# A change to a kernel

A Trainium2 kernel in raw Bass. Each change is traced through the code before it is run; then its result is given, and at the end why.

## The inputs

From the reference program:

~~~python
kernel_name = 'mk_adj_resnorm_d4_adj_r2_0bdf18'
~~~

The reference program's inputs, by name, type and shape:

~~~text
x: float32 [64, 128, 256]
adj: float32 [64, 128, 128]
nodemask: float32 [64, 128]
L0_gnn_W: float32 [256, 512]
L1_gnn_Wv: float32 [256, 256]
L1_gnn_bv: float32 [256]
L1_gnn_aw: float32 [512, 1]
L1_gnn_ab: float32 [1]
L1_gnn_Wk: float32 [3, 256, 256]
L1_gnn_bk: float32 [3, 256]
L2_gnn_Wqk: float32 [256, 512]
L2_gnn_Wv: float32 [256, 256]
L3_gnn_W_qk: float32 [128, 256]
L3_gnn_W_v: float32 [256, 256]
~~~

## The kernel

This version passes the check below. Parts that the changes do not touch are left out, as marked.

~~~python
from contextlib import ExitStack
import concourse.bass as bass
from concourse import mybir
F32 = mybir.dt.float32
F16 = mybir.dt.float16
ALU = mybir.AluOpType
ACT = mybir.ActivationFunctionType
AX_X = mybir.AxisListType.X
P = 128
G = 64
D = 256
C = D // P
ATT = 64
U = 8
QUAD = 4
SCALE = 64.0
PROD = SCALE * SCALE
DEG_EPS = 1e-6
ROW_EPS = 1e-12
LN_EPS = 1e-5
SLOPE = 0.2
N_LOADS = 12
BIAS_STEP = 7
PREP_ACT = 14
PREP_DVE = 27
QUEUE = 2
class Item:
    def __init__(self, index, pos):
        self.index, self.pos = index, pos
    def ring(self, depth):
        return self.pos % depth
    def count(self, back=0):
        return self.index + (1 - back)
class Step:
    def __init__(self, index, pos):
        self.index, self.pos = index, pos
    def item(self, offset):
        if isinstance(self.index, int) and not 0 <= self.index + offset < G:
            return None
        return Item(self.index + offset, (self.pos + offset) % U)
def run_steps(eng, lead, lag, body, first=1):
    first = max(first, -(-lag // U))
    last = (G - lead) // U
    for t in range(-lead, first * U):
        body(Step(t, t % U))
    with eng.Fori(first, last) as o:
        for v in range(U):
            body(Step(o * U + v, v))
    for t in range(last * U, G + lag):
        body(Step(t, t % U))
def wait(eng, sem, count):
    if isinstance(count, int) and count <= 0:
        return
    eng.wait_ge(sem, count)
def gnn_stack(nc, x_in, adj_in, mask_in, w0_in, wv1_in, bv1_in, aw1_in, ab1_in, wk1_in, bk1_in,
              wqk2_in, wv2_in, wqk3_in, wv3_in, out):
    with ExitStack() as ctx:
        def sb(name, shape, dt=F32):
            return ctx.enter_context(nc.sbuf_tensor(name, shape, dt))
        def sem(name):
            return ctx.enter_context(nc.semaphore(name))
# ... lines 62 to 76 left out
        score_c = sb("score_c", [P, 1])
        ident = sb("ident", [P, P])
        ident16 = sb("ident16", [P, P], F16)
# ... lines 80 to 82 left out
        def staged(words):
            a = used[0]
            used[0] += 2 * words
            assert used[0] <= G * 2 * P
            return stage[:, a:a + 2 * words].bitcast(F32)
# ... lines 88 to 98 left out
        def ring_of(layer, shape, dt=F32):
            size = 2 // (1 if dt == F32 else 2)
            for n in shape:
                size *= n
            at = taken[layer]
            taken[layer] += size
            flat = shared[:, at:at + size]
            flat = flat.bitcast(F32) if dt == F32 else flat
            names = "abc"[:len(shape)]
            sizes = dict(zip(names[1:], shape[1:]))
            return flat.rearrange(f"p ({' '.join(names)}) -> p {' '.join(names)}", **sizes)
# ... lines 110 to 128 left out
        lk = ring_of(1, [2, P])
# ... lines 130 to 132 left out
        rsum = sb("rsum", [P, 2, 1])
        rinv = sb("rinv", [P, 2, 1])
        tr = ring_of(1, [2, 2, P], F16)
        tr_t = ring_of(1, [2, 2, P], F16)
        yh = ring_of(1, [2, 2, D], F16)
        zh = ring_of(1, [2, 2, D], F16)
        hr = ring_of(1, [2, D])
# ... lines 140 to 145 left out
        pexp = ring_of(2, [2, P])[0:QUAD]
        psums = sb("psums", [QUAD, 2, 1])
        pinv = sb("pinv", [QUAD, 2, 1])
        prow = ring_of(2, [2, P])[0:QUAD]
# ... lines 150 to 152 left out
        bst = sb("bst", [P, 8, 6])
# ... lines 154 to 157 left out
        bank = [ctx.enter_context(nc.psum_tensor(f"bank{i}", [P, 512], F32)) for i in range(8)]
        bank16 = [b[:].bitcast(F16) for b in bank]
# ... lines 160 to 167 left out
        prep_dve = sem("prep_dve")
# ... lines 169 to 186 left out
        xwb_done = sem("xwb_done")
        xwa_done = sem("xwa_done")
        u_done = sem("u_done")
        lk_done = sem("lk_done")
# ... lines 191 to 193 left out
        rinv_done = sem("rinv_done")
        thi_done = sem("thi_done")
        tlo_done = sem("tlo_done")
        trt_done = sem("trt_done")
        tt_done = sem("tt_done")
        yhi_done = sem("yhi_done")
        ylo_done = sem("ylo_done")
        ty_done = sem("ty_done")
        zhi_done = sem("zhi_done")
        zlo_done = sem("zlo_done")
        tz_done = sem("tz_done")
        relu_done = sem("relu_done")
# ... lines 206 to 215 left out
        pexp_done = [None, None, sem("pexp_done2"), sem("pexp_done3")]
        pinv_done = [None, None, sem("pinv_done2"), sem("pinv_done3")]
        prow_done = [None, None, sem("prow_done2"), sem("prow_done3")]
# ... lines 219 to 221 left out
        res_done = [sem(f"res_done{n}") for n in range(4)]
        stats_done = [sem(f"stats_done{n}") for n in range(4)]
# ... lines 224 to 229 left out
        RES_LAG = [1, 1, 6, 6]
        NORM_LAG = [r + 6 for r in RES_LAG]
        block = ctx.enter_context(nc.Block())
        @block.sync
        def _(sp):
            def load(q, i):
                sp.dma_start(adj[:, bass.ds(q * QUAD, QUAD), :],
                             adj_in[bass.ds(q * QUAD, QUAD)].rearrange("g n m -> n g m"))\
                    .then_inc(a_loaded[i], 16)
                sp.dma_start(x[:, bass.ds(q * QUAD, QUAD), :],
                             x_in[bass.ds(q * QUAD, QUAD)].rearrange("g n d -> n g d"))\
                    .then_inc(x_loaded[i], 16)
            for i in range(QUEUE):
                load(i, i)
            with sp.Fori(1, G // QUAD // QUEUE) as r:
                for i in range(QUEUE):
                    sp.wait_ge(a_loaded[i], 16 * r)
                    sp.wait_ge(x_loaded[i], 16 * r)
                    load(r * QUEUE + i, i)
            with sp.Fori(0, G // 2) as h:
                sp.wait_ge(norm_done[3], 2 * h + 2)
                sp.dma_start(out[bass.ds(h * 2, 2)].rearrange("g n d -> n g d"),
                             x[:, bass.ds(h * 2, 2), :]).then_inc(stored, 16)
            sp.wait_ge(stored, 16 * (G // 2))
        @block.gpsimd
        def _(pool):
            nc.gpsimd.memset(ident[:], 0.0).then_inc(ident_ready, 1)
            nc.gpsimd.memset(ident16[:], 0.0).then_inc(ident_ready, 1)
            pool.wait_ge(ident_ready, 2)
            for m in (ident, ident16):
                nc.gpsimd.affine_select(out=m[:], in_=m[:], compare_op=ALU.not_equal, fill=1.0, base=0,
                                        pattern=[[-1, P]], channel_multiplier=1).then_inc(ident_ready, 1)
            nc.gpsimd.memset(minus_half[:], -0.5).then_inc(pool_ready, 1)
            pool.wait_ge(pool_ready, 1)
            nc.gpsimd.tensor_tensor(rstd[:, 0, :], minus_half[:], minus_half[:], ALU.mult).then_inc(pool_ready, 1)
            pool.wait_ge(pool_ready, 2)
            def inverse_root(n, g):
                if g is None or g.pos % QUAD != QUAD - 1:
                    return
                r = g.ring(8) // QUAD
                wait(pool, veps_done[n], g.count())
                if n and isinstance(g.index, int) and g.index < U:
                    pool.wait_ge(norm_done[n - 1], G)
                wait(pool, norm_done[n], g.count(8))
                nc.gpsimd.tensor_tensor(rstd[:, r, :], veps[:, r, :], minus_half[:], ALU.pow)\
                    .then_inc(rstd_done[n], QUAD)
            def step0(s):
                if g := s.item(3):
                    if g.pos % QUAD == 0:
                        pool.wait_ge(x_loaded[g.pos // QUAD], (g.index - g.pos) * 2 + 16)
                    wait(pool, tr0_done, g.count(2))
                    nc.gpsimd.tensor_copy(x_fixed[:, g.ring(2), :], x[:, g.index, :])\
                        .then_inc(x_fixed_done, 1)
                inverse_root(0, s.item(-RES_LAG[0] - 1))
            run_steps(pool, 3, RES_LAG[0] + 1, step0, first=2)
            for n in (1, 2, 3):
                def step(s, n=n):
                    if g := s.item(3):
                        wait(pool, hi_done[n], g.count())
                        wait(pool, (trx_done if n == 1 else ax_done if n == 2 else trx_done)[n], g.count(4))
                        nc.gpsimd.tensor_tensor(lo[:, g.ring(4), :], x[:, g.index, :], hi[:, g.ring(4), :],
                                                ALU.subtract).then_inc(lo_done[n], 1)
                    inverse_root(n, s.item(-RES_LAG[n] - 1))
                run_steps(pool, 3, RES_LAG[n] + 1, step, first=2)
        @block.scalar
        def _(act):
            act.dma_start(w0_nat, w0_in.rearrange("(c p) f -> p c f", p=P)).then_inc(w0_loaded, 16)
            act.dma_start(mask_nat[0:G, :], mask_in).then_inc(w0_loaded, 16)
            loads = [
                (rows[:, 0:2 * D], aw1_in.rearrange("(a n) -> a n", a=1)),
# ... lines 300 to 312 left out
            act.wait_ge(prep_pe, 1)
            nc.scalar.activation(w0[:, 0, :], bank[0][:], ACT.Copy).then_inc(prep_act, 1)
            nc.scalar.activation(w0[:, 1, :], bank[1][:], ACT.Copy).then_inc(prep_act, 1)
            nc.scalar.activation(mask_t[:], bank[7][:, 0:G], ACT.Copy).then_inc(prep_act, 1)
            act.wait_ge(prep_pe, 2)
            nc.scalar.activation(wqk2_t[:, 0:2, :].rearrange("p a d -> p (a d)"), bank[2][:], ACT.Copy)\
# ... lines 319 to 322 left out
            nc.scalar.activation(w3_f[:, :, 0:P], bank[5][:, 0:C * P].rearrange("p (c e) -> p c e", c=C),
                                 ACT.Copy).then_inc(prep_act, 1)
            nc.scalar.activation(w3_f[:, :, P:3 * P], bank[6][:].rearrange("p (c e) -> p c e", c=C),
                                 ACT.Copy).then_inc(prep_act, 1)
            act.wait_ge(prep_pe, 4)
            nc.scalar.activation(w2_f[:, :, 0:D], bank[4][:].rearrange("p (c e) -> p c e", c=C),
                                 ACT.Copy).then_inc(prep_act, 1)
            act.wait_ge(prep_pe, 5)
            nc.scalar.activation(bcast[:, 0:2 * D], bank[0][:], ACT.Copy).then_inc(prep_act, 1)
            nc.scalar.activation(bcast[:, 2 * D:4 * D], bank[1][:], ACT.Copy).then_inc(prep_act, 1)
            nc.scalar.activation(bsum[:, 3:4], bank[2][:, 0:1], ACT.Copy).then_inc(prep_act, 1)
            act.wait_ge(w_loaded, 16 * N_LOADS)
            nc.scalar.activation(w1[0][:, :, 0:3 * D], wk_f.rearrange("p c k f -> p c (k f)"), ACT.Copy,
                                 scale=SCALE).then_inc(prep_act, 1)
            act.wait_ge(prep_act, 8)
            nc.scalar.activation(w2[0][:], w2_f, ACT.Copy, scale=SCALE).then_inc(prep_act, 1)
            nc.scalar.activation(w3[0][:], w3_f, ACT.Copy, scale=SCALE).then_inc(prep_act, 1)
            act.wait_ge(prep_act, PREP_ACT)
            act.wait_ge(prep_dve, PREP_DVE)
            def step0(s):
                if g := s.item(2):
                    wait(act, tr0_done, g.count())
                    wait(act, ay_done, g.count(4))
                    nc.scalar.activation(xa[:, g.ring(4), :], bank[g.ring(2)][:, 0:D + P], ACT.Copy)\
                        .then_inc(xa_done, 1)
                    nc.scalar.activation(an_t[:, g.index, 0, :], bank[g.ring(2)][:, D:D + P], ACT.Copy)
                    nc.scalar.activation(am_t[:, g.index, 0, :], bank[g.ring(2)][:, D:D + P], ACT.Copy,
                                         scale=mask_t[:, bass.ds(g.index, 1)]).then_inc(ahi_done, 1)
                if g := s.item(0):
                    wait(act, xw0_done, g.count())
                    nc.scalar.activation(y0[:, g.ring(4), :], bank[2 + g.ring(4)][:, D:2 * D], ACT.Copy,
                                         scale=1.0 / SCALE).then_inc(y0_done, 1)
            run_steps(act, 2, 0, step0)
            def split_hi(n, g):
                wait(act, norm_done[n - 1], g.count())
                wait(act, (trx_done if n != 2 else ax_done)[n], g.count(4))
                if n > 1 and isinstance(g.index, int) and g.index < 4:
                    act.wait_ge((trx_done if n != 3 else ax_done)[n - 1], G)
                nc.scalar.activation(hi[:, g.ring(4), :], x[:, g.index, :], ACT.Copy).then_inc(hi_done[n], 1)
            def save_xt(n, g, last_reader, depth=8):
                wait(act, trx_done[n], g.count())
                wait(act, last_reader[n], g.count(depth))
                if n > 1 and isinstance(g.index, int) and g.index < depth:
                    act.wait_ge(last_reader[n - 1], G)
                nc.scalar.activation(xt[:, g.ring(8), :, :].rearrange("p c n -> p (c n)"),
                                     bank16[g.ring(2)][:, 0:4 * P], ACT.Copy).then_inc(xt_done[n], 1)
            def step1(s):
                if g := s.item(-1):
                    wait(act, tz_done, g.count())
                    wait(act, res_done[1], g.count(2))
                    nc.scalar.activation(hr[:, g.ring(2), :], bank[4 + g.ring(2)][:, 0:D], ACT.Relu,
                                         scale=1.0 / SCALE).then_inc(relu_done, 1)
                if g := s.item(3):
                    split_hi(1, g)
                if g := s.item(0):
                    wait(act, trt_done, g.count())
                    wait(act, tz_done, g.count(2))
                    nc.scalar.activation(tr_t[:, g.ring(2), :, :].rearrange("p h n -> p (h n)"),
                                         bank16[6 + g.ring(2)][:, 0:2 * P], ACT.Copy).then_inc(tt_done, 1)
                if g := s.item(2):
                    save_xt(1, g, xt_last)
                if g := s.item(0):
                    wait(act, ty_done, g.count())
                    nc.scalar.activation(zh[:, g.ring(2), 0, :], bank[4 + g.ring(2)][:, D:2 * D], ACT.Copy,
                                         scale=1.0 / SCALE).then_inc(zhi_done, 1)
                if g := s.item(1):
                    wait(act, lk_done, g.count())
                    wait(act, alpha_done, g.count(2))
                    nc.scalar.activation(ex[:, g.ring(2), :], lk[:, g.ring(2), :], ACT.Exp,
                                         scale=1.0 / PROD).then_inc(ex_done, 1)
                    wait(act, ty_done, g.count(2))
                    nc.scalar.activation(yh[:, g.ring(2), 0, :], bank[2 + g.ring(2)][:, 0:D], ACT.Copy,
                                         scale=1.0 / SCALE).then_inc(yhi_done, 1)
            run_steps(act, 3, 1, step1)
            def softmax_exp(n, g):
                r = g.ring(8) // QUAD
                wait(act, nmax_done[n], g.count())
                wait(act, pback[n], g.count(8))
                if n == 3 and isinstance(g.index, int) and g.index < U:
                    act.wait_ge(pback[2], G)
                nc.scalar.activation(pexp[:, r, :], bank[7][0:QUAD, 0:P], ACT.Exp, bias=nmax[:, r, :],
                                     accum_out=psums[:, r, :]).then_inc(pexp_done[n], QUAD)
            def step2(s):
                if g := s.item(3):
# ... lines 407 to 409 left out
                if g := s.item(1):
                    wait(act, qx_done[2], g.count())
                    wait(act, dot_done[2], g.count(2))
                    if isinstance(g.index, int) and g.index < 2:
                        act.wait_ge(res_done[1], G)
                    nc.scalar.activation(hr[:, g.ring(2), :], bank[2 + g.ring(2)][:, 0:D], ACT.Copy)\
                        .then_inc(q_saved[2], 1)
# ... lines 417 to 419 left out
            def step3(s):
# ... lines 421 to 424 left out
                if g := s.item(1):
# ... lines 426 to 429 left out
                    nc.scalar.activation(kh[:, g.ring(2), 0, :], bank[2 + g.ring(2)][:, ATT:2 * ATT], ACT.Copy,
                                         scale=1.0 / SCALE).then_inc(khi_done, 1)
                if (g := s.item(-1)) and g.pos % QUAD == QUAD - 1:
                    softmax_exp(3, g)
            run_steps(act, 3, 1, step3, first=2)
        @block.vector
        def _(dve):
            done = [0]
            def prep(ins):
                done[0] += 1
                ins.then_inc(prep_dve, 1)
                dve.wait_ge(prep_dve, done[0])
            v = nc.vector
            prep(v.memset(ones1[:], 1.0))
# ... lines 444 to 473 left out
            prep(v.scalar_tensor_tensor(out=w1[1][:, :, 0:3 * D], in0=wk_f.rearrange("p c k f -> p c (k f)"),
                                        scalar=SCALE, in1=w1[0][:, :, 0:3 * D], op0=ALU.mult, op1=ALU.subtract))
            prep(v.scalar_tensor_tensor(out=w2[1][:], in0=w2_f, scalar=SCALE, in1=w2[0][:],
                                        op0=ALU.mult, op1=ALU.subtract))
            prep(v.scalar_tensor_tensor(out=w3[1][:], in0=w3_f, scalar=SCALE, in1=w3[0][:],
                                        op0=ALU.mult, op1=ALU.subtract))
            assert done[0] == PREP_DVE, done
            def norm_tail(n, s):
                r_lag = RES_LAG[n]
                scale2 = 1.0 if n == 0 else PROD
                to = 1.0 / PROD if n < 3 else 1.0
                if g := s.item(-r_lag - 1):
                    dve.wait_ge(prep_dve, PREP_DVE)
                    wait(dve, stats_done[n], g.count())
                    v.bn_aggr(mv[:, g.ring(8) // QUAD, g.ring(QUAD), :], bst[:, g.ring(8), :])\
                        .then_inc(aggr_done[n], 1)
                    if g.pos % QUAD == QUAD - 1:
                        r = g.ring(8) // QUAD
                        wait(dve, aggr_done[n], g.count())
                        v.tensor_scalar(veps[:, r, :], mv[:, r, :, 1], scale2 * LN_EPS, to, ALU.add, ALU.mult)\
                            .then_inc(veps_done[n], QUAD)
                if g := s.item(-r_lag):
                    dve.wait_ge(prep_dve, PREP_DVE)
                    wait(dve, res_done[n], g.count())
                    v.bn_stats(bst[:, g.ring(8), :], x[:, g.index, :]).then_inc(stats_done[n], 1)
                if (g := s.item(-r_lag - 2)) and g.pos % QUAD == QUAD - 1:
                    r = g.ring(8) // QUAD
                    wait(dve, rstd_done[n], g.count())
                    v.scalar_tensor_tensor(out=nb[:, r, :], in0=mv[:, r, :, 0], scalar=-1.0,
                                           in1=rstd[:, r, :], op0=ALU.mult, op1=ALU.mult)\
                        .then_inc(nb_done[n], QUAD)
                if g := s.item(-NORM_LAG[n]):
                    r, k = g.ring(8) // QUAD, g.ring(QUAD)
                    wait(dve, nb_done[n], g.count(-(QUAD - 1 - k)))
                    v.tensor_scalar(x[:, g.index, :], x[:, g.index, :], rstd[:, r, k:k + 1],
                                    nb[:, r, k:k + 1], ALU.mult, ALU.add).then_inc(norm_done[n], 1)
            def step0(s):
                if g := s.item(-1):
                    wait(dve, ay_done, g.count())
                    v.scalar_tensor_tensor(out=x[:, g.index, :], in0=bank[2 + g.ring(4)][:, 0:D], scalar=0.0,
                                           in1=x[:, g.index, :], op0=ALU.max, op1=ALU.add)\
                        .then_inc(res_done[0], 1)
                norm_tail(0, s)
                if (g := s.item(4)) and g.pos % QUAD == 0:
                    r = g.pos // QUAD
                    cols = bass.ds(g.index, QUAD)
                    dve.wait_ge(a_loaded[r], (g.index - g.pos) * 2 + 16)
                    v.tensor_reduce(dg[:, r, :], adj[:, cols, :], AX_X, ALU.add).then_inc(deg_done, QUAD)
                    wait(dve, deg_done, g.count(1 - QUAD))
                    v.tensor_scalar(deg_m[:, cols], dg[:, r, :], DEG_EPS, None, ALU.max)\
                        .then_inc(degm_done, QUAD)
                    wait(dve, degm_done, g.count(1 - QUAD))
                    v.reciprocal(rdeg[:, r, :], deg_m[:, cols]).then_inc(rdeg_done, QUAD)
                if g := s.item(3):
                    r, k = g.pos // QUAD, g.pos % QUAD
                    wait(dve, rdeg_done, g.count(k + 1 - QUAD))
                    wait(dve, tr0_done, g.count(4))
                    v.tensor_scalar(an[:, g.ring(4), :], adj[:, g.index, :], rdeg[:, r, k:k + 1], SCALE,
                                    ALU.mult, ALU.mult).then_inc(an_done, 1)
                if g := s.item(2):
                    wait(dve, ahi_done, g.count())
                    a_t = bank[g.ring(2)][:, D:D + P]
                    v.tensor_tensor(an_t[:, g.index, 1, :], a_t, an_t[:, g.index, 0, :], ALU.subtract)
                    v.scalar_tensor_tensor(out=am_t[:, g.index, 1, :], in0=a_t,
                                           scalar=mask_t[:, bass.ds(g.index, 1)], in1=am_t[:, g.index, 0, :],
                                           op0=ALU.mult, op1=ALU.subtract).then_inc(alo_done, 1)
            run_steps(dve, 4, NORM_LAG[0], step0)
            def step1(s):
                if g := s.item(-1):
                    wait(dve, relu_done, g.count())
                    v.tensor_tensor(x[:, g.index, :], x[:, g.index, :], hr[:, g.ring(2), :], ALU.add)\
                        .then_inc(res_done[1], 1)
                norm_tail(1, s)
                if g := s.item(1):
                    xwb = bank[2 + g.ring(2)]
                    wait(dve, xwb_done, g.count())
                    v.tensor_scalar(u[:, g.ring(2), :], xwb[:, D + 2:D + 2 + P], xwb[:, D:D + 1],
                                    score_c[:, 0:1], ALU.add, ALU.add).then_inc(u_done, 1)
                    wait(dve, u_done, g.count())
                    v.scalar_tensor_tensor(out=lk[:, g.ring(2), :], in0=u[:, g.ring(2), :], scalar=SLOPE,
                                           in1=u[:, g.ring(2), :], op0=ALU.mult, op1=ALU.max)\
                        .then_inc(lk_done, 1)
                if g := s.item(0):
                    wait(dve, zhi_done, g.count())
                    v.scalar_tensor_tensor(out=zh[:, g.ring(2), 1, :], in0=bank[4 + g.ring(2)][:, D:2 * D],
                                           scalar=1.0 / SCALE, in1=zh[:, g.ring(2), 0, :],
                                           op0=ALU.mult, op1=ALU.subtract).then_inc(zlo_done, 1)
                if g := s.item(1):
                    r = g.ring(2)
                    wait(dve, ex_done, g.count())
                    v.scalar_tensor_tensor(out=alpha[:, r, :], in0=adj[:, g.index, :], scalar=1.0,
                                           in1=ex[:, r, :], op0=ALU.mult, op1=ALU.mult,
                                           accum_out=asum[:, r, :]).then_inc(alpha_done, 1)
                    wait(dve, yhi_done, g.count())
                    v.scalar_tensor_tensor(out=yh[:, r, 1, :], in0=bank[2 + r][:, 0:D], scalar=1.0 / SCALE,
                                           in1=yh[:, r, 0, :], op0=ALU.mult, op1=ALU.subtract)\
                        .then_inc(ylo_done, 1)
                    wait(dve, alpha_done, g.count())
                    v.tensor_scalar(rsum[:, r, :], asum[:, r, :], ROW_EPS, 1.0 / SCALE, ALU.add, ALU.mult)\
                        .then_inc(rsum_done, 1)
                    wait(dve, rsum_done, g.count())
                    v.reciprocal(rinv[:, r, :], rsum[:, r, :]).then_inc(rinv_done, 1)
                    wait(dve, rinv_done, g.count())
                    v.tensor_scalar(tr[:, r, 0, :], alpha[:, r, :], rinv[:, r, :], None, ALU.mult)\
                        .then_inc(thi_done, 1)
                    wait(dve, thi_done, g.count())
                    v.scalar_tensor_tensor(out=tr[:, r, 1, :], in0=alpha[:, r, :], scalar=rinv[:, r, :],
                                           in1=tr[:, r, 0, :], op0=ALU.mult, op1=ALU.subtract)\
                        .then_inc(tlo_done, 1)
            run_steps(dve, 1, NORM_LAG[1], step1)
            v.tensor_scalar(logit_d[:], deg_m[:], 1.0 / (8 * PROD * PROD), None, ALU.mult)\
                .then_inc(coef_done, 1)
            v.scalar_tensor_tensor(out=logit_c[:], in0=deg_m[:], scalar=1.0 / (16 * PROD * PROD),
                                   in1=mask_t[:], op0=ALU.mult, op1=ALU.mult).then_inc(coef_done, 1)
            dve.wait_ge(coef_done, 2)
            def gate_steps(n, width, s):
                if (g := s.item(-3)) and g.pos % QUAD == QUAD - 1:
                    r = g.ring(8) // QUAD
                    wait(dve, pback[n], g.count())
                    v.tensor_copy(pcol[:, r, :], bank[7][:, P:P + QUAD]).then_inc(pcol_done[n], QUAD)
                if g := s.item(-RES_LAG[n]):
                    r, k = g.ring(8) // QUAD, g.ring(QUAD)
                    wait(dve, v_done[n], g.count())
                    wait(dve, pcol_done[n], g.count(k + 1 - QUAD))
                    v.scalar_tensor_tensor(out=x[:, g.index, :], in0=bank[4 + g.ring(2)][:, 0:D],
                                           scalar=pcol[:, r, k:k + 1], in1=x[:, g.index, :],
                                           op0=ALU.mult, op1=ALU.add).then_inc(res_done[n], 1)
                norm_tail(n, s)
                if (g := s.item(-1)) and g.pos % QUAD == QUAD - 1:
                    r = g.ring(8) // QUAD
                    wait(dve, turned[n], g.count())
                    v.tensor_reduce(pmax[:, r, :], bank[7][0:QUAD, 0:P], AX_X, ALU.max)\
                        .then_inc(pmax_done[n], QUAD)
                    wait(dve, pmax_done[n], g.count())
                    v.tensor_scalar(nmax[:, r, :], pmax[:, r, :], -1.0, None, ALU.mult)\
                        .then_inc(nmax_done[n], QUAD)
                if n == 3 and (g := s.item(1)):
                    wait(dve, khi_done, g.count())
                    v.scalar_tensor_tensor(out=kh[:, g.ring(2), 1, :], in0=bank[2 + g.ring(2)][:, ATT:2 * ATT],
                                           scalar=1.0 / SCALE, in1=kh[:, g.ring(2), 0, :],
                                           op0=ALU.mult, op1=ALU.subtract).then_inc(klo_done, 1)
                if g := s.item(0):
                    r, k = g.ring(8) // QUAD, g.ring(QUAD)
                    wait(dve, ax_done[n], g.count())
                    wait(dve, q_saved[n], g.count())
                    v.scalar_tensor_tensor(out=junk[:, g.ring(2), 0:width],
                                           in0=bank[2 + g.ring(2)][:, D:D + width], scalar=1.0,
                                           in1=(hr if n == 2 else qs)[:, g.ring(2), :],
                                           op0=ALU.mult, op1=ALU.mult, accum_out=dots[:, r, k:k + 1])\
                        .then_inc(dot_done[n], 1)
                    if k == QUAD - 1:
                        wait(dve, dot_done[n], g.count())
                        v.tensor_tensor(logits[:, r, :], dots[:, r, :],
                                        (logit_c if n == 2 else logit_d)[:, bass.ds(g.index - k, QUAD)],
                                        ALU.mult).then_inc(logit_done[n], QUAD)
                if (g := s.item(-2)) and g.pos % QUAD == QUAD - 1:
                    r = g.ring(8) // QUAD
                    wait(dve, pexp_done[n], g.count())
                    v.reciprocal(pinv[:, r, :], psums[:, r, :]).then_inc(pinv_done[n], QUAD)
                    wait(dve, pinv_done[n], g.count())
                    v.tensor_scalar(prow[:, r, :], pexp[:, r, :], pinv[:, r, :], 1.0 / SCALE,
                                    ALU.mult, ALU.mult).then_inc(prow_done[n], QUAD)
            run_steps(dve, 0, NORM_LAG[2], lambda s: gate_steps(2, D, s))
            run_steps(dve, 1, NORM_LAG[3], lambda s: gate_steps(3, ATT, s))
        @block.tensor
        def _(pe):
            pe.wait_ge(ident_ready, 4)
            pe.wait_ge(w0_loaded, 32)
            for c in range(C):
                for half in range(2):
                    for o in range(2):
                        at = half * D + o * P
                        nc.tensor.transpose(bank[c][:, at:at + P],
                                            w0_nat[:, o, half * D + c * P:half * D + (c + 1) * P], ident[:])
            nc.tensor.transpose(bank[7][:, 0:G], mask_nat[0:G, :], ident[0:G, 0:G]).then_inc(prep_pe, 1)
            pe.wait_ge(w_loaded, 16 * N_LOADS)
            for a in range(4):
# ... lines 651 to 667 left out
            t.then_inc(prep_pe, 1)
            pe.wait_ge(prep_dve, BIAS_STEP)
            nc.tensor.matmul(bank[0][:], ones_row[:], rows[:, 0:2 * D], start=True, stop=True)
            nc.tensor.matmul(bank[1][:], ones_row[:], rows[:, 2 * D:4 * D], start=True, stop=True)
            nc.tensor.matmul(bank[2][:, 0:2], ones_row[:], rows[:, 4 * D:4 * D + 2], start=True, stop=True)\
                .then_inc(prep_pe, 1)
            pe.wait_ge(prep_act, 11)
            def split_product(dst, left, right, first, last=True):
                for n, (a, b) in enumerate(((0, 0), (0, 1), (1, 0))):
                    m = nc.tensor.matmul(dst, left(a), right(b), start=first and n == 0, stop=last and n == 2,
                                         skip_group_check=True)
                return m
            def step0(s):
                if g := s.item(2):
                    wait(pe, x_fixed_done, g.count())
                    wait(pe, an_done, g.count())
                    wait(pe, alo_done, g.count(2))
                    b = bank[g.ring(2)]
                    for c in range(C):
                        nc.tensor.transpose(b[:, c * P:(c + 1) * P], x_fixed[:, g.ring(2), c * P:(c + 1) * P],
                                            ident[:])
                    nc.tensor.transpose(b[:, D:D + P], an[:, g.ring(4), :], ident[:]).then_inc(tr0_done, 1)
                if g := s.item(1):
                    wait(pe, xa_done, g.count())
                    wait(pe, res_done[0], g.count(4))
                    for c in range(C):
                        m = nc.tensor.matmul(bank[2 + g.ring(4)][:], xa[:, g.ring(4), c * P:(c + 1) * P],
                                             w0[:, c, :], start=(c == 0), stop=False, skip_group_check=True)
                    m.then_inc(xw0_done, 1)
                if g := s.item(0):
                    wait(pe, y0_done, g.count())
                    nc.tensor.matmul(bank[2 + g.ring(4)][:, 0:D], xa[:, g.ring(4), D:D + P], y0[:, g.ring(4), :],
                                     start=False, stop=True, skip_group_check=True).then_inc(ay_done, 1)
            run_steps(pe, 2, 0, step0)
            def turn_x(n, g):
                wait(pe, lo_done[n], g.count())
                wait(pe, xt_done[n], g.count(2))
                for h, part in enumerate((hi, lo)):
                    for c in range(C):
                        at = (2 * h + c) * P
                        t = nc.tensor.transpose(bank16[g.ring(2)][:, at:at + P],
                                                part[:, g.ring(4), c * P:(c + 1) * P], ident16[:])
                t.then_inc(trx_done[n], 1)
            def times_x(dst, g, w, a, b, first):
                for c in range(C):
                    m = split_product(dst, lambda h: xt[:, g.ring(8), 2 * h + c, :],
                                      lambda h: w[h][:, c, a:b], first and c == 0, c == C - 1)
                return m
            def step1(s):
                if g := s.item(1):
                    b = bank[2 + g.ring(2)]
                    wait(pe, xt_done[1], g.count())
                    wait(pe, ylo_done, g.count(2))
                    times_x(b[:, 0:D + 2], g, w1, 2 * D, 3 * D + 2, True)
                    for c in range(C):
                        m = split_product(b[:, D + 2:D + 2 + P], lambda h: vj[h][:, c, :],
                                          lambda h: xt[:, g.ring(8), 2 * h + c, :], False, c == C - 1)
                    m.then_inc(xwb_done, 1)
                if g := s.item(0):
                    wait(pe, tlo_done, g.count())
                    wait(pe, tt_done, g.count(2))
                    for h in range(2):
                        t = nc.tensor.transpose(bank16[6 + g.ring(2)][:, h * P:(h + 1) * P],
                                                tr[:, g.ring(2), h, :], ident16[:])
                    t.then_inc(trt_done, 1)
                if g := s.item(2):
                    turn_x(1, g)
                if g := s.item(0):
                    wait(pe, tt_done, g.count())
                    wait(pe, ylo_done, g.count())
                    split_product(bank[4 + g.ring(2)][:, D:2 * D], lambda h: tr_t[:, g.ring(2), h, :],
                                  lambda h: yh[:, g.ring(2), h, :], False).then_inc(ty_done, 1)
                if g := s.item(1):
                    b = bank[4 + g.ring(2)]
                    wait(pe, relu_done, g.count(2))
                    times_x(b[:], g, w1, 0, 2 * D, True)
                    nc.tensor.matmul(b[:, 0:D], ones1[:], bias1[:], start=False, stop=False,
                                     skip_group_check=True).then_inc(xwa_done, 1)
                if g := s.item(0):
                    wait(pe, zlo_done, g.count())
                    split_product(bank[4 + g.ring(2)][:, 0:D], lambda h: tr_t[:, g.ring(2), h, :],
                                  lambda h: zh[:, g.ring(2), h, :], False).then_inc(tz_done, 1)
            pe.wait_ge(alo_done, G)
            pe.wait_ge(res_done[0], G)
            run_steps(pe, 2, 0, step1)
            def gate_steps(n, s):
                if g := s.item(0):
                    b = bank[2 + g.ring(2)]
                    wait(pe, q_saved[n], g.count())
                    if n == 2:
                        split_product(b[:, D:2 * D], lambda h: am_t[:, g.index, h, :],
                                      lambda h: (hi, lo)[h][:, g.ring(4), :], False).then_inc(ax_done[2], 1)
                    else:
                        wait(pe, klo_done, g.count())
                        split_product(b[:, D:D + ATT], lambda h: an_t[:, g.index, h, :],
                                      lambda h: kh[:, g.ring(2), h, :], False).then_inc(ax_done[3], 1)
                if g := s.item(2):
                    turn_x(n, g)
                if g := s.item(1):
                    wait(pe, xt_done[n], g.count())
                    wait(pe, dot_done[n], g.count(2))
                    width = D if n == 2 else 2 * ATT
                    times_x(bank[2 + g.ring(2)][:, 0:width], g, w2 if n == 2 else w3, 0, width, True)\
                        .then_inc(qx_done[n], 1)
                if (g := s.item(-1)) and g.pos % QUAD == QUAD - 1:
                    wait(pe, logit_done[n], g.count())
                    wait(pe, pcol_done[n], g.count(4))
                    nc.tensor.matmul(bank[7][0:QUAD, 0:P], logits[:, g.ring(8) // QUAD, :], ident[:],
                                     start=True, stop=True).then_inc(turned[n], QUAD)
                if (g := s.item(-2)) and g.pos % QUAD == QUAD - 1:
                    wait(pe, prow_done[n], g.count())
                    nc.tensor.matmul(bank[7][:, P:P + QUAD], prow[:, g.ring(8) // QUAD, :],
                                     ident[0:QUAD, 0:QUAD], start=True, stop=True).then_inc(pback[n], QUAD)
                if g := s.item(1 - RES_LAG[n]):
                    wait(pe, res_done[n], g.count(2))
                    a = D if n == 2 else P
                    times_x(bank[4 + g.ring(2)][:, 0:D], g, w2 if n == 2 else w3, a, a + D, True)\
                        .then_inc(v_done[n], 1)
            pe.wait_ge(xt_done[1], G)
            pe.wait_ge(ylo_done, G)
            pe.wait_ge(relu_done, G)
            pe.wait_ge(tt_done, G)
            run_steps(pe, 2, RES_LAG[2] - 1, lambda s: gate_steps(2, s))
            pe.wait_ge(xt_done[2], G)
            pe.wait_ge(dot_done[2], G)
            pe.wait_ge(res_done[2], G)
            pe.wait_ge(pcol_done[2], G)
            run_steps(pe, 2, RES_LAG[3] - 1, lambda s: gate_steps(3, s))
_INPUTS = ["x", "adj", "nodemask", "L0_gnn_W", "L1_gnn_Wv", "L1_gnn_bv", "L1_gnn_aw", "L1_gnn_ab",
           "L1_gnn_Wk", "L1_gnn_bk", "L2_gnn_Wqk", "L2_gnn_Wv", "L3_gnn_W_qk", "L3_gnn_W_v"]
def kernel(**inputs):
# ... lines 799 to 803 left out
    for name in _INPUTS:
# ... lines 805 to 808 left out
        args.append(nc.dram_tensor(f"in_{name}", a.shape, mybir.dt.from_np(a.dtype), kind="ExternalInput").ap())
    out = nc.dram_tensor("out_x", (G, P, D), F32, kind="ExternalOutput").ap()
# ... lines 811 to 814 left out
~~~

## The check

Each version is built for the chip and then run in the instruction-level simulator with its race detector on. The run must end, and the outputs must be finite and agree with the reference within bounds. A version can fail by a data race, a semaphore race, a deadlock, NaN or inf, wrong values, a read of memory that it has not written, or a refusal by the build. The simulator fills memory that was never written with NaN and refuses most reads of bytes that still belong to an earlier tile.

## Change 1, to the kernel above

~~~diff
--- before.py
+++ after.py
@@ -283,14 +283,15 @@
                 inverse_root(0, s.item(-RES_LAG[0] - 1))
             run_steps(pool, 3, RES_LAG[0] + 1, step0, first=2)
             for n in (1, 2, 3):
-                def step(s, n=n):
-                    if g := s.item(3):
+                lead = 4 if n == 1 else 3
+                def step(s, n=n, lead=lead):
+                    if g := s.item(lead):
                         wait(pool, hi_done[n], g.count())
                         wait(pool, (trx_done if n == 1 else ax_done if n == 2 else trx_done)[n], g.count(4))
                         nc.gpsimd.tensor_tensor(lo[:, g.ring(4), :], x[:, g.index, :], hi[:, g.ring(4), :],
                                                 ALU.subtract).then_inc(lo_done[n], 1)
                     inverse_root(n, s.item(-RES_LAG[n] - 1))
-                run_steps(pool, 3, RES_LAG[n] + 1, step, first=2)
+                run_steps(pool, lead, RES_LAG[n] + 1, step, first=2)
         @block.scalar
         def _(act):
             act.dma_start(w0_nat, w0_in.rearrange("(c p) f -> p c f", p=P)).then_inc(w0_loaded, 16)
@@ -372,28 +373,29 @@
                     wait(act, res_done[1], g.count(2))
                     nc.scalar.activation(hr[:, g.ring(2), :], bank[4 + g.ring(2)][:, 0:D], ACT.Relu,
                                          scale=1.0 / SCALE).then_inc(relu_done, 1)
-                if g := s.item(3):
-                    split_hi(1, g)
                 if g := s.item(0):
                     wait(act, trt_done, g.count())
                     wait(act, tz_done, g.count(2))
                     nc.scalar.activation(tr_t[:, g.ring(2), :, :].rearrange("p h n -> p (h n)"),
                                          bank16[6 + g.ring(2)][:, 0:2 * P], ACT.Copy).then_inc(tt_done, 1)
-                if g := s.item(2):
+                if g := s.item(3):
                     save_xt(1, g, xt_last)
+                if g := s.item(4):
+                    split_hi(1, g)
                 if g := s.item(0):
                     wait(act, ty_done, g.count())
                     nc.scalar.activation(zh[:, g.ring(2), 0, :], bank[4 + g.ring(2)][:, D:2 * D], ACT.Copy,
                                          scale=1.0 / SCALE).then_inc(zhi_done, 1)
-                if g := s.item(1):
+                if g := s.item(2):
+                    wait(act, u_done, g.count())
+                    wait(act, ty_done, g.count(2))
+                    nc.scalar.activation(yh[:, g.ring(2), 0, :], bank[2 + g.ring(2)][:, 0:D], ACT.Copy,
+                                         scale=1.0 / SCALE).then_inc(yhi_done, 1)
                     wait(act, lk_done, g.count())
                     wait(act, alpha_done, g.count(2))
                     nc.scalar.activation(ex[:, g.ring(2), :], lk[:, g.ring(2), :], ACT.Exp,
                                          scale=1.0 / PROD).then_inc(ex_done, 1)
-                    wait(act, ty_done, g.count(2))
-                    nc.scalar.activation(yh[:, g.ring(2), 0, :], bank[2 + g.ring(2)][:, 0:D], ACT.Copy,
-                                         scale=1.0 / SCALE).then_inc(yhi_done, 1)
-            run_steps(act, 3, 1, step1)
+            run_steps(act, 4, 1, step1)
             def softmax_exp(n, g):
                 r = g.ring(8) // QUAD
                 wait(act, nmax_done[n], g.count())
@@ -478,11 +480,15 @@
             prep(v.scalar_tensor_tensor(out=w3[1][:], in0=w3_f, scalar=SCALE, in1=w3[0][:],
                                         op0=ALU.mult, op1=ALU.subtract))
             assert done[0] == PREP_DVE, done
-            def norm_tail(n, s):
-                r_lag = RES_LAG[n]
+            def norm_stats(n, s):
+                if g := s.item(-RES_LAG[n]):
+                    dve.wait_ge(prep_dve, PREP_DVE)
+                    wait(dve, res_done[n], g.count())
+                    v.bn_stats(bst[:, g.ring(8), :], x[:, g.index, :]).then_inc(stats_done[n], 1)
+            def norm_aggr(n, s):
                 scale2 = 1.0 if n == 0 else PROD
                 to = 1.0 / PROD if n < 3 else 1.0
-                if g := s.item(-r_lag - 1):
+                if g := s.item(-RES_LAG[n] - 1):
                     dve.wait_ge(prep_dve, PREP_DVE)
                     wait(dve, stats_done[n], g.count())
                     v.bn_aggr(mv[:, g.ring(8) // QUAD, g.ring(QUAD), :], bst[:, g.ring(8), :])\
@@ -492,11 +498,8 @@
                         wait(dve, aggr_done[n], g.count())
                         v.tensor_scalar(veps[:, r, :], mv[:, r, :, 1], scale2 * LN_EPS, to, ALU.add, ALU.mult)\
                             .then_inc(veps_done[n], QUAD)
-                if g := s.item(-r_lag):
-                    dve.wait_ge(prep_dve, PREP_DVE)
-                    wait(dve, res_done[n], g.count())
-                    v.bn_stats(bst[:, g.ring(8), :], x[:, g.index, :]).then_inc(stats_done[n], 1)
-                if (g := s.item(-r_lag - 2)) and g.pos % QUAD == QUAD - 1:
+            def norm_apply(n, s):
+                if (g := s.item(-RES_LAG[n] - 2)) and g.pos % QUAD == QUAD - 1:
                     r = g.ring(8) // QUAD
                     wait(dve, rstd_done[n], g.count())
                     v.scalar_tensor_tensor(out=nb[:, r, :], in0=mv[:, r, :, 0], scalar=-1.0,
@@ -507,6 +510,10 @@
                     wait(dve, nb_done[n], g.count(-(QUAD - 1 - k)))
                     v.tensor_scalar(x[:, g.index, :], x[:, g.index, :], rstd[:, r, k:k + 1],
                                     nb[:, r, k:k + 1], ALU.mult, ALU.add).then_inc(norm_done[n], 1)
+            def norm_tail(n, s):
+                norm_aggr(n, s)
+                norm_stats(n, s)
+                norm_apply(n, s)
             def step0(s):
                 if g := s.item(-1):
                     wait(dve, ay_done, g.count())
@@ -539,25 +546,6 @@
                                            op0=ALU.mult, op1=ALU.subtract).then_inc(alo_done, 1)
             run_steps(dve, 4, NORM_LAG[0], step0)
             def step1(s):
-                if g := s.item(-1):
-                    wait(dve, relu_done, g.count())
-                    v.tensor_tensor(x[:, g.index, :], x[:, g.index, :], hr[:, g.ring(2), :], ALU.add)\
-                        .then_inc(res_done[1], 1)
-                norm_tail(1, s)
-                if g := s.item(1):
-                    xwb = bank[2 + g.ring(2)]
-                    wait(dve, xwb_done, g.count())
-                    v.tensor_scalar(u[:, g.ring(2), :], xwb[:, D + 2:D + 2 + P], xwb[:, D:D + 1],
-                                    score_c[:, 0:1], ALU.add, ALU.add).then_inc(u_done, 1)
-                    wait(dve, u_done, g.count())
-                    v.scalar_tensor_tensor(out=lk[:, g.ring(2), :], in0=u[:, g.ring(2), :], scalar=SLOPE,
-                                           in1=u[:, g.ring(2), :], op0=ALU.mult, op1=ALU.max)\
-                        .then_inc(lk_done, 1)
-                if g := s.item(0):
-                    wait(dve, zhi_done, g.count())
-                    v.scalar_tensor_tensor(out=zh[:, g.ring(2), 1, :], in0=bank[4 + g.ring(2)][:, D:2 * D],
-                                           scalar=1.0 / SCALE, in1=zh[:, g.ring(2), 0, :],
-                                           op0=ALU.mult, op1=ALU.subtract).then_inc(zlo_done, 1)
                 if g := s.item(1):
                     r = g.ring(2)
                     wait(dve, ex_done, g.count())
@@ -568,19 +556,48 @@
                     v.scalar_tensor_tensor(out=yh[:, r, 1, :], in0=bank[2 + r][:, 0:D], scalar=1.0 / SCALE,
                                            in1=yh[:, r, 0, :], op0=ALU.mult, op1=ALU.subtract)\
                         .then_inc(ylo_done, 1)
+                    if s.pos == 0 and (before := s.item(-2)):
+                        wait(dve, res_done[1], before.count())
                     wait(dve, alpha_done, g.count())
                     v.tensor_scalar(rsum[:, r, :], asum[:, r, :], ROW_EPS, 1.0 / SCALE, ALU.add, ALU.mult)\
                         .then_inc(rsum_done, 1)
+                norm_aggr(1, s)
+                if g := s.item(1):
                     wait(dve, rsum_done, g.count())
-                    v.reciprocal(rinv[:, r, :], rsum[:, r, :]).then_inc(rinv_done, 1)
+                    v.reciprocal(rinv[:, g.ring(2), :], rsum[:, g.ring(2), :]).then_inc(rinv_done, 1)
+                norm_apply(1, s)
+                if g := s.item(1):
+                    r = g.ring(2)
                     wait(dve, rinv_done, g.count())
                     v.tensor_scalar(tr[:, r, 0, :], alpha[:, r, :], rinv[:, r, :], None, ALU.mult)\
                         .then_inc(thi_done, 1)
+                if g := s.item(-1):
+                    wait(dve, relu_done, g.count())
+                    v.tensor_tensor(x[:, g.index, :], x[:, g.index, :], hr[:, g.ring(2), :], ALU.add)\
+                        .then_inc(res_done[1], 1)
+                if g := s.item(1):
+                    r = g.ring(2)
                     wait(dve, thi_done, g.count())
                     v.scalar_tensor_tensor(out=tr[:, r, 1, :], in0=alpha[:, r, :], scalar=rinv[:, r, :],
                                            in1=tr[:, r, 0, :], op0=ALU.mult, op1=ALU.subtract)\
                         .then_inc(tlo_done, 1)
-            run_steps(dve, 1, NORM_LAG[1], step1)
+                if g := s.item(2):
+                    xwb = bank[2 + g.ring(2)]
+                    wait(dve, xwb_done, g.count())
+                    v.tensor_scalar(u[:, g.ring(2), :], xwb[:, D + 2:D + 2 + P], xwb[:, D:D + 1],
+                                    score_c[:, 0:1], ALU.add, ALU.add).then_inc(u_done, 1)
+                if g := s.item(0):
+                    wait(dve, zhi_done, g.count())
+                    v.scalar_tensor_tensor(out=zh[:, g.ring(2), 1, :], in0=bank[4 + g.ring(2)][:, D:2 * D],
+                                           scalar=1.0 / SCALE, in1=zh[:, g.ring(2), 0, :],
+                                           op0=ALU.mult, op1=ALU.subtract).then_inc(zlo_done, 1)
+                norm_stats(1, s)
+                if g := s.item(2):
+                    wait(dve, u_done, g.count())
+                    v.scalar_tensor_tensor(out=lk[:, g.ring(2), :], in0=u[:, g.ring(2), :], scalar=SLOPE,
+                                           in1=u[:, g.ring(2), :], op0=ALU.mult, op1=ALU.max)\
+                        .then_inc(lk_done, 1)
+            run_steps(dve, 2, NORM_LAG[1], step1)
             v.tensor_scalar(logit_d[:], deg_m[:], 1.0 / (8 * PROD * PROD), None, ALU.mult)\
                 .then_inc(coef_done, 1)
             v.scalar_tensor_tensor(out=logit_c[:], in0=deg_m[:], scalar=1.0 / (16 * PROD * PROD),
@@ -591,6 +608,13 @@
                     r = g.ring(8) // QUAD
                     wait(dve, pback[n], g.count())
                     v.tensor_copy(pcol[:, r, :], bank[7][:, P:P + QUAD]).then_inc(pcol_done[n], QUAD)
+                if (g := s.item(-2)) and g.pos % QUAD == QUAD - 1:
+                    r = g.ring(8) // QUAD
+                    wait(dve, pexp_done[n], g.count())
+                    v.reciprocal(pinv[:, r, :], psums[:, r, :]).then_inc(pinv_done[n], QUAD)
+                    wait(dve, pinv_done[n], g.count())
+                    v.tensor_scalar(prow[:, r, :], pexp[:, r, :], pinv[:, r, :], 1.0 / SCALE,
+                                    ALU.mult, ALU.mult).then_inc(prow_done[n], QUAD)
                 if g := s.item(-RES_LAG[n]):
                     r, k = g.ring(8) // QUAD, g.ring(QUAD)
                     wait(dve, v_done[n], g.count())
@@ -626,13 +650,6 @@
                         v.tensor_tensor(logits[:, r, :], dots[:, r, :],
                                         (logit_c if n == 2 else logit_d)[:, bass.ds(g.index - k, QUAD)],
                                         ALU.mult).then_inc(logit_done[n], QUAD)
-                if (g := s.item(-2)) and g.pos % QUAD == QUAD - 1:
-                    r = g.ring(8) // QUAD
-                    wait(dve, pexp_done[n], g.count())
-                    v.reciprocal(pinv[:, r, :], psums[:, r, :]).then_inc(pinv_done[n], QUAD)
-                    wait(dve, pinv_done[n], g.count())
-                    v.tensor_scalar(prow[:, r, :], pexp[:, r, :], pinv[:, r, :], 1.0 / SCALE,
-                                    ALU.mult, ALU.mult).then_inc(prow_done[n], QUAD)
             run_steps(dve, 0, NORM_LAG[2], lambda s: gate_steps(2, D, s))
             run_steps(dve, 1, NORM_LAG[3], lambda s: gate_steps(3, ATT, s))
         @block.tensor
@@ -714,7 +731,16 @@
                                       lambda h: w[h][:, c, a:b], first and c == 0, c == C - 1)
                 return m
             def step1(s):
-                if g := s.item(1):
+                if g := s.item(0):
+                    wait(pe, tlo_done, g.count())
+                    wait(pe, tt_done, g.count(2))
+                    for h in range(2):
+                        t = nc.tensor.transpose(bank16[6 + g.ring(2)][:, h * P:(h + 1) * P],
+                                                tr[:, g.ring(2), h, :], ident16[:])
+                    t.then_inc(trt_done, 1)
+                if g := s.item(3):
+                    turn_x(1, g)
+                if g := s.item(2):
                     b = bank[2 + g.ring(2)]
                     wait(pe, xt_done[1], g.count())
                     wait(pe, ylo_done, g.count(2))
@@ -723,15 +749,6 @@
                         m = split_product(b[:, D + 2:D + 2 + P], lambda h: vj[h][:, c, :],
                                           lambda h: xt[:, g.ring(8), 2 * h + c, :], False, c == C - 1)
                     m.then_inc(xwb_done, 1)
-                if g := s.item(0):
-                    wait(pe, tlo_done, g.count())
-                    wait(pe, tt_done, g.count(2))
-                    for h in range(2):
-                        t = nc.tensor.transpose(bank16[6 + g.ring(2)][:, h * P:(h + 1) * P],
-                                                tr[:, g.ring(2), h, :], ident16[:])
-                    t.then_inc(trt_done, 1)
-                if g := s.item(2):
-                    turn_x(1, g)
                 if g := s.item(0):
                     wait(pe, tt_done, g.count())
                     wait(pe, ylo_done, g.count())
@@ -749,7 +766,7 @@
                                   lambda h: zh[:, g.ring(2), h, :], False).then_inc(tz_done, 1)
             pe.wait_ge(alo_done, G)
             pe.wait_ge(res_done[0], G)
-            run_steps(pe, 2, 0, step1)
+            run_steps(pe, 3, 0, step1)
             def gate_steps(n, s):
                 if g := s.item(0):
                     b = bank[2 + g.ring(2)]
~~~

### Trace

1. Hunks in order.
- Pool: layer 1's `lo` lead goes from 3 to 4 (`hi`, `lo` ring 4, `trx_done`).
- ACT `step1`: `save_xt` moves to item 3, `split_hi` to item 4, and `yh`/`ex` to item 2. `yh` now precedes `ex` and waits on `u_done`. Lead becomes 4.
- DVE: `norm_tail` splits into aggr, stats and apply, with its order kept for the other layers.
- DVE `step1`: reordered. `u`/`lk` move to item 2, `res` falls between the two `tr` writes, and stats come late. Lead becomes 2.
- DVE `gate_steps`: the `pinv`/`prow` block moves up before the residual.
- PE `step1`: the `tr` transpose goes first, `turn_x` at item 3, the `xwb` product at item 2 (banks 2, 3). Lead becomes 3.

2. Loop bounds. U=8, G=64. DVE lead 2, lag 7: Python trips t=-2..7, loop o=1..6 (t=8..55), tail 56..70. PE lead 3 has last=(61)//8=7, ACT lead 4 has 60//8=7, and Pool lead 4 with first=2 also gives 7. In the loop the largest item is 55+4=59 and the smallest is 8-7=1. At t=-2, `s.item(2)` has pos (6+2)%8=0, matching index 0. No index leaves 0..63.

3. Is bank 2+ring(2) overwritten early? At PE step s, item s+2 shares its bank with item s. `wait(pe, ylo_done, g.count(2))` asks for s+1, so `ylo`(s) has completed. `ylo`(s) waited on `yhi_done`(s), and that ACT copy waited on `u_done`(s). All three readers of the old contents are therefore ordered before the start matmul.

4. Can ACT and DVE read one of these banks together? `yh` hi now runs before `ex`, so the former cover through `lk_done` is gone. Its replacement is `wait(act, u_done, g.count())`: the DVE read of that bank for `u` has finished first. DVE's later read of `bank[2 + r]` waits on `yhi_done`. While ACT reads item s+2's bank, DVE's zh read uses banks 4/5. The Trainium skill's PSUM page makes any two engines on one bank and quadrant a collision; here the accesses are serialized.

5. `yh`, `lk`, `u`, `ex` rings of 2. `yhi`(s+2) overwrites `yh`(s), whose reader is `ty`(s); `wait(act, ty_done, g.count(2))` asks s+1. `lk`(s+2) overwrites what `ex`(s) read; DVE began step s by waiting for `ex_done` of s+1. `u`(s+2) overwrites what `lk`(s) read, and `ex`(s) waited on `lk_done`(s). `ex`(s+2) waits for `alpha_done` of s. Closed.

6. Does `tr`(s+1) overwrite `tr`(s-1) before PE has transposed it? DVE formerly waited `relu_done`(s-1) before this write; that wait now falls after the `thi` write. What remains is `yhi_done`(s+1), and ACT held that copy for `ty_done` of s-1. PE issues `ty`(s-1) after the transposes of s-1, and `ty` itself waits `tt_done`(s-1), which ACT raises after `trt_done`(s-1). So the transposes have completed. The same chain covers `alpha` and `rinv`: `trt`(s-1) waited on `tlo_done`(s-1). ACT passes the `ty_done` wait before issuing `ex`(s+1), so the `alpha` write is covered also.

7. `hi`/`lo` ring 4 with lead 4. `hi`(s+4) overwrites `hi`(s); `g.count(4)` on `trx_done` asks s+1, so transposes of s, and hence `lo`(s), are done. `turn_x`(s+3) needs `xt_done` of s+1 for banks 0/1. `xt`(s+3) replaces s-5 under `last_reader`; `xt_last` is among lines left out, but the last printed reader, `xwa`(s-5), was issued at PE step s-6. `trx`(s+3), which `save_xt` awaits, comes later on PE, whose matmuls complete in program order.

8. Deadlock, middle trip s. PE: `trt`(s) needs `tlo`(s), DVE step s-1; `turn_x`(s+3) needs `lo`(s+3), Pool s-1, fed by `hi`(s+3), ACT s-1; `xwb`(s+2) needs `xt`(s+2), ACT s-1, and `ylo`(s), DVE s-1; `ty`(s) needs `tt`(s).
ACT s: relu(s-1) needs `tz`(s-1), PE s-1; `tt`(s) needs `trt`(s); `xt`(s+3) needs `trx`(s+3), before `xwb` on PE; `zh`(s) needs `ty`(s); `yh`(s+2) needs `u`(s+2).
DVE s: `ex`(s+1), `yhi`(s+1) from ACT s-1; relu(s-1) from ACT s; `u`(s+2) from `xwb`; `zhi`(s) from ACT before its `u` wait; `lk`(s+2) follows, then ACT's `ex`(s+2).
PE finishes with `xwa`(s+1), needing relu(s-1), and `tz`(s), needing `zlo`(s). No back edge.

9. First trips. ACT t=-4 writes `hi`(0); Pool t=-4 `lo`(0); PE t=-3 transposes 0 once `alo_done` and `res_done[0]` reach 64; ACT t=-3 saves `xt`(0), then writes `hi`(1). At PE t=-2, `turn_x`(1) needs `hi`(1), already issued, and `xwb`(0) needs `xt`(0). Nothing circular. Layers share storage through `ring_of`, with allocations left out; the new rings are first written after PE's start waits.

10. Norm pieces. At step s `bn_aggr` takes s-2, whose stats were issued at s-1 and are waited for. Stats of s-1 run after `res`(s-1), with a wait on `res_done`. They overwrite `bst`(s-9); the grouped `aggr_done` wait covers at least s-5. `nb` for s-3 waits `rstd_done`: Pool produces it at step s-1, needing `veps`(s-3), DVE s-1, and `lo`(s+3), whose `hi`(s+3) precedes `ex`(s+1) on ACT. Pool's `norm_done` count(8) asks for s-11, normalised at s-4. At pos 0 the added `res_done[1]` wait names s-2, done by DVE at s-1; at t=0 `before` is None.

11. Tail: at t=62 item 2 is None and item 1 is 63; at t=65 Pool handles item 63 for `rstd`; DVE normalises 63 at t=70. Producers reach G in every counter. Layer 2's entry waits are unchanged, and `ylo_done` at G still implies `u` and `yhi` read.

12. `gate_steps`: `prow`(s-2) now waits `pexp` before the residual. `pexp`(s-2) needs `nmax`(s-2), DVE s-1; layer 3 prints `softmax_exp` at item -1, so ACT s-1. PE s-1 needs `dot`(s-2), `logit`(s-2), `klo`(s-1) and older residuals, all earlier on DVE. step2's line for `softmax_exp` is left out; the old block also sat in step s. Bank 7 remains chained: turned, pmax, pexp, prow, pback, pcol. `pinv` keeps its wait before `prow`.

13. Weighing. No new operand changes engine legality. The riskiest access is the `tr`(s+1) write moved ahead of the relu wait, closed by `wait(act, ty_done, g.count(2))` ahead of `yhi`. Bank 2/3 sharing is closed by the `u_done` wait. The residual risk lies in lines left out. The forecast is a pass.

Verdict before the run: it passes the check (chance of passing: 88 in 100).

### Result

The version passed the check.

## Why change 1 passed

A near version failed with a data race:

~~~text
PsumBankConflict: PSUM bank conflict (core 0): Activation READ(bank2) and the earlier DVE READ(bank2) both use PSUM bank 2, partitions 0-31, and nothing orders them: the earlier instruction is DVE instruction #556 and engine Activation is only synchronized with DVE instructions through #548.
[cut]
~~~

From that version to this one:

~~~diff
--- before.py
+++ after.py
@@ -388,5 +388,5 @@
                                          scale=1.0 / SCALE).then_inc(zhi_done, 1)
                 if g := s.item(2):
-                    wait(act, xwb_done, g.count())
+                    wait(act, u_done, g.count())
                     wait(act, ty_done, g.count(2))
                     nc.scalar.activation(yh[:, g.ring(2), 0, :], bank[2 + g.ring(2)][:, 0:D], ACT.Copy,
@@ -582,4 +582,9 @@
                                            in1=tr[:, r, 0, :], op0=ALU.mult, op1=ALU.subtract)\
                         .then_inc(tlo_done, 1)
+                if g := s.item(2):
+                    xwb = bank[2 + g.ring(2)]
+                    wait(dve, xwb_done, g.count())
+                    v.tensor_scalar(u[:, g.ring(2), :], xwb[:, D + 2:D + 2 + P], xwb[:, D:D + 1],
+                                    score_c[:, 0:1], ALU.add, ALU.add).then_inc(u_done, 1)
                 if g := s.item(0):
                     wait(dve, zhi_done, g.count())
@@ -587,9 +592,4 @@
                                            scalar=1.0 / SCALE, in1=zh[:, g.ring(2), 0, :],
                                            op0=ALU.mult, op1=ALU.subtract).then_inc(zlo_done, 1)
-                if g := s.item(2):
-                    xwb = bank[2 + g.ring(2)]
-                    wait(dve, xwb_done, g.count())
-                    v.tensor_scalar(u[:, g.ring(2), :], xwb[:, D + 2:D + 2 + P], xwb[:, D:D + 1],
-                                    score_c[:, 0:1], ALU.add, ALU.add).then_inc(u_done, 1)
                 norm_stats(1, s)
                 if g := s.item(2):
~~~

The easiest place to break is the read of bank 2/3 by two engines. In `step1`, DVE reads `xwb` for `u` and ACT reads `bank[2 + g.ring(2)][:, 0:D]` for `yh`, both fed by one PE group. Columns differ, but the bank and quadrants are the same. The Trainium skill's PSUM page counts reads against reads as a collision, and the message applies the same rule.

Before the change ACT reached the `yh` copy only after `wait(act, lk_done, g.count())`. DVE issues `lk` after `wait(dve, u_done, g.count())`, so the `u` read was complete. The change puts `yh` ahead of `ex` and loses that cover. The line `wait(act, u_done, g.count())` restores it, and DVE's own second read, for `yh` low, waits on `yhi_done`.

The near version had `wait(act, xwb_done, g.count())` there: it orders ACT after PE only, so both engines could read at once. Its message, "Activation READ(bank2) and the earlier DVE READ(bank2)", synchronized only through #548 and not #556, fits that pair. #556 is likely the `u` read, as the message does not name the operation.

On a chip. No chip run of this version is shown, and a pass in the simulator leaves that open.

The trace in hindsight. Step 4 decided it: it noticed that "the former cover through `lk_done` is gone" and named `wait(act, u_done, g.count())` as the replacement, the very line the near version lacks. Step 12 rested partly on left-out lines, since layer 2's `softmax_exp` call is not printed; steps 7 and 9 also met omissions (`xt_last`, the ring allocations). The pass settles, for the simulator, the doubts about a cycle in layer 2's moved `prow` block and about `xt` reuse.

To carry over. When a PSUM read is moved ahead of the instruction whose wait covered it, check that its new wait covers the other engine's read of that bank, or that the other read waits for this one; waiting for the matmul alone on both engines leaves two readers unordered.
